# A change to a kernel

A Trainium2 kernel in Tile for eight cores. Each change is traced through the code before it is run; then its result is given, and at the end why.

## The inputs

From the reference program:

~~~python
kernel_name = 'mk_macaron_d2_jaxref_r8_4f1001'
~~~

The reference program's inputs, by name, type and shape, before any split over the cores:

~~~text
L0_attn_hidden_states: bfloat16 [4, 1024, 256]
L0_attn_Wq: bfloat16 [2048, 256]
L0_attn_bq: bfloat16 [2048]
L0_attn_Wk: bfloat16 [512, 256]
L0_attn_bk: bfloat16 [512]
L0_attn_Wv: bfloat16 [512, 256]
L0_attn_bv: bfloat16 [512]
L0_attn_Wo: bfloat16 [256, 2048]
L0_ffn_weight: bfloat16 [256, 256]
L0_ffn_bias: bfloat16 [256]
L1_attn_w_qkv: bfloat16 [256, 6144]
L1_attn_w_out: bfloat16 [2048, 256]
L1_ffn_Wr: bfloat16 [256, 1]
L1_ffn_br: bfloat16 [1]
L1_ffn_W1: bfloat16 [256, 1024]
L1_ffn_b1: bfloat16 [1024]
L1_ffn_W2: bfloat16 [1024, 256]
L1_ffn_b2: bfloat16 [256]
~~~

## The kernel

This version passes the check below. Lines that stand in the diff are not repeated here, as marked.

~~~python
from concourse import mybir, bass
from concourse.kernels.custom_comms.operand import DstId, get_peer_info, remote_transfer
from concourse.libnrt import PhysicalAddress
from concourse.masks import make_identity
from concourse.replica_groups import logical_to_physical_core_id
F32 = mybir.dt.float32
BF = mybir.dt.bfloat16
HF = mybir.dt.float16
AF = mybir.ActivationFunctionType
OP = mybir.AluOpType
AX = mybir.AxisListType
MAGIC = 12582912.0
POOL = mybir.EngineType.Pool
SC = 1.0 / 128.0**0.5
def input_shard_spec():
    return {
        "L0_attn_hidden_states": (("core_a", "core_b"), "hbm", None),
        "L1_attn_w_out": ("hbm", None),
    }
def kernel(tc, ins, outs):
    nc = tc.nc
    ins = {k: v.ap() for k, v in ins.items()}
    V, S, G, PE = nc.vector, nc.scalar, nc.gpsimd, nc.tensor
    with (
        tc.sbuf_pool(name="wp", bufs=1) as wp,
        tc.sbuf_pool(name="rot", bufs=2) as rot,
        tc.psum_pool(name="ps", bufs=2) as psS,
        tc.psum_pool(name="pm", bufs=4) as psM,
    ):
        bpc = tc.sbuf_pool(name="bp", bufs=1)
        bp = bpc.__enter__()
        def big():
# ... lines 33 to 71 stand in the diff
            for c in range(3):
                nc.sync.dma_start(
# ... lines 74 to 141 stand in the diff
            for i in range(8):
# ... lines 143 to 148 stand in the diff
                tp = mid(BF)
# ... lines 150 to 244 stand in the diff
                    r = arm.logical % 8
                    peer = PhysicalAddress.from_phys(logical_to_physical_core_id(arm.logical - r + (r ^ 1)))
                    info = get_peer_info(arm.pa, peer)
                    cc.remote_dma_fused(
                        [
                            remote_transfer(
                                dst_ids=[DstId(rid=peer.rid, pnc=peer.pnc)],
                                dma_engine_mask=info.peer_dma_mask,
                                remote_sem=cc.sems[k].sem,
                                src=src,
                                dst=dst,
                            )
# ... lines 257 to 263 stand in the diff
            vB = bp.tile([128, 4, 512], BF, name="vB")
            for j in range(4):
                kp = mid()
                for k in range(2):
                    PE.matmul(kp[:], yB[:, k, j * 128 : j * 128 + 128], wkvT[:, k, 0:512], start=k == 0, stop=False)
                PE.matmul(kp[:], onesb[0:1, :], bkr[:], start=False, stop=True)
                vp = mid()
                for k in range(2):
                    PE.matmul(vp[:], yB[:, k, j * 128 : j * 128 + 128], wkvT[:, k, 512:1024], start=k == 0, stop=False)
                PE.matmul(vp[:], onesb[0:1, :], bvr[:], start=False, stop=True)
                e = rot.tile([128, 512], BF, name="e")
                S.activation(e[:], kp[:], AF.Exp)
                V.tensor_scalar(e[:], e[:], 1.0, None, op0=OP.min)
                V.scalar_tensor_tensor(sk[:, j, :], kp[:], 0.0, e[:], op0=OP.max, op1=OP.add)
                S.copy(vB[:, j, :], vp[:])
            ksp = mid()
            for g in range(4):
                for j in range(4):
                    PE.matmul(ksp[:, g : g + 1], sk[:, j, g * 128 : g * 128 + 128], onesb[:, 0:1], start=j == 0, stop=j == 3)
            kvp = mid()
            for g in range(4):
                for j in range(4):
                    PE.matmul(
                        kvp[:, g * 128 : g * 128 + 128],
                        vB[:, j, g * 128 : g * 128 + 128],
                        sk[:, j, g * 128 : g * 128 + 128],
                        start=j == 0,
                        stop=j == 3,
                    )
            kvs = bp.tile([128, 516], F32, name="kvs")
# ... lines 294 to 349 stand in the diff
                V.scalar_tensor_tensor(cb[:].unsqueeze(2), mv[:, :, 0:1], -1.0, ca[:].unsqueeze(2), op0=OP.mult, op1=OP.mult)
                V.tensor_scalar(ca[:], ca[:], 1.0, None, op0=OP.add)
# ... lines 352 to 407 stand in the diff
            def qkT(h):
                qT = ep.tile([128, 1024], HF, name="qT", bufs=2)
                kT = ep.tile([128, 1024], HF, name="kT", bufs=2)
                for c, dst in ((0, qT), (1, kT)):
                    for hf in range(2):
                        pp = mid()
                        for k in range(2):
                            PE.matmul(pp[:], wqkv[:, k, c, h * 128 : h * 128 + 128], yTall[:, hf, k, :], start=k == 0, stop=k == 1)
                        V.tensor_copy(dst[:, hf * 512 : hf * 512 + 512], pp[:])
                return qT, kT
            def vproj(q):
                for kt in range(8):
                    pp = mid()
                    for k in range(2):
                        PE.matmul(
                            pp[:], yTall[:, kt // 4, k, (kt % 4) * 128 : (kt % 4) * 128 + 128],
                            wqkv[:, k, 2, q * 512 : q * 512 + 512], start=k == 0, stop=k == 1,
                        )
                    V.tensor_copy(vE[:, kt, q * 4 : q * 4 + 4, 0:128], pp[:].rearrange("p (a b) -> p a b", a=4))
            def scores(qT, kT):
                P = ep.tile([128, 8, 1024], BF, name="P", bufs=2)
                for kt in range(8):
                    sp = big()
                    for hf in range(2):
                        PE.matmul(sp[:, hf * 512 : hf * 512 + 512], kT[:, kt * 128 : kt * 128 + 128], qT[:, hf * 512 : hf * 512 + 512], start=True, stop=True)
                    S.activation(P[:, kt, :], sp[:], AF.Exp, bias=negc[:], scale=SC)
                return P
            sums = ep.tile([128, 8, 8], F32, name="sums")
            def av(h, P):
                for g0, n in ((0, 3), (3, 3), (6, 2)):
                    op_ = mid()
                    for i in range(n):
                        qt = g0 + i
                        for kt in range(8):
                            PE.matmul(op_[:, i * 129 : i * 129 + 129], P[:, kt, qt * 128 : qt * 128 + 128], vE[:, kt, h, :], start=kt == 0, stop=kt == 7)
                    ov = op_[:, 0 : n * 129].rearrange("p (a b) -> p a b", b=129)
                    V.tensor_copy(sums[:, h, g0 : g0 + n].unsqueeze(2), ov[:, :, 128:129])
                    rs = rot.tile([128, 3], F32, name="rs")
                    V.reciprocal(rs[:, 0:n], sums[:, h, g0 : g0 + n])
                    on = rot.tile([128, 3, 128], BF, name="on")
                    V.tensor_tensor(on[:, 0:n, :], ov[:, :, 0:128], rs[:, 0:n].unsqueeze(2).to_broadcast([128, n, 128]), op=OP.mult)
                    tp = mid(BF)
                    for i in range(n):
                        PE.transpose(tp[:, i * 128 : i * 128 + 128], on[:, i, :], idb[:])
                    V.tensor_copy(OT[:, h, g0 * 128 : (g0 + n) * 128], tp[:, 0 : n * 128])
            qk = qkT(0)
            vproj(0)
            prev = None
            for h in range(8):
                P = scores(*qk)
                if h < 7:
                    qk = qkT(h + 1)
                if h == 2:
                    vproj(1)
                if prev is not None:
                    av(h - 1, prev)
                prev = P
            av(7, prev)
            psend = ep.tile([128, 4, 256], F32, name="psend")
            for qt in range(4, 8):
                op_ = mid()
# ... lines 469 to 475 stand in the diff
                for h in range(8):
# ... lines 477 to 484 stand in the diff
~~~

## The check

Each version is built for the chip and then run in the instruction-level simulator with its race detector on. The run must end, and the outputs must be finite and agree with the reference within bounds. A version can fail by a data race, a semaphore race, a deadlock, NaN or inf, wrong values, a read of memory that it has not written, or a refusal by the build. The simulator fills memory that was never written with NaN and refuses most reads of bytes that still belong to an earlier tile. Tile gives a tile its slot at its first write; tiles of one tag take their slots in the order in which the code first writes them, while other ready work may be reordered; a deadlock over slots is found when the kernel is built. The race detector takes semaphore waits and drains, with what follows from them, as order. Queue order serves between TensorE's matmuls and transposes, except in the row-tile case below; on another engine it does not order a compute instruction's write after an earlier compute instruction's read, whatever the distance. It also counts as data races, when nothing orders them, two engines on one PSUM bank and 32-partition quadrant, reads included; two matmuls from different row tiles of one tiling mode into one bank and quadrant; and two Pool instructions in which different Q7 cores both read or both write the same 16 partitions, the cores being counted from each operand's start partition. A wait on an engine's compute instruction covers its earlier compute instructions. Most reads of SBUF or PSUM bytes last written under another tensor's name are refused, padding included.

## Change 1, to the kernel above

~~~diff
--- before.py
+++ after.py
@@ -33,39 +33,31 @@
             return psS.tile([128, 1024], F32, name="big")
         def mid(dt=F32):
             return psM.tile([128, 512 if dt == F32 else 1024], dt, name="mid")
-        x = rot.tile([128, 4, 256], F32, name="xn", bufs=3)
-        xin = wp.tile([128, 1024], BF, name="xin")
-        nc.sync.dma_start(out=xin[:], in_=ins["L0_attn_hidden_states"].flatten().rearrange("(p f) -> p f", p=128))
+        x_in = ins["L0_attn_hidden_states"].flatten().rearrange("(p j f) -> p j f", p=128, j=4)
+        xin = wp.tile([128, 4, 256], BF, name="xin")
+        nc.sync.dma_start(out=xin[:, 0:2], in_=x_in[:, 0:2])
+        nc.scalar.dma_start(out=xin[:, 2:4], in_=x_in[:, 2:4])
         wfn = bp.tile([128, 2, 256], BF, name="wfn")
-        nc.scalar.dma_start(out=wfn[:], in_=ins["L0_ffn_weight"].rearrange("(k p) d -> p k d", p=128))
-        wkn = bp.tile([128, 4, 256], BF, name="wkn")
-        nc.sync.dma_start(out=wkn[:], in_=ins["L0_attn_Wk"].rearrange("(k p) d -> p k d", p=128))
-        wvn = bp.tile([128, 4, 256], BF, name="wvn")
-        nc.scalar.dma_start(out=wvn[:], in_=ins["L0_attn_Wv"].rearrange("(k p) d -> p k d", p=128))
-        wqn = bp.tile([128, 16, 256], BF, name="wqn")
-        nc.sync.dma_start(out=wqn[:], in_=ins["L0_attn_Wq"].rearrange("(k p) d -> p k d", p=128))
-        won = bp.tile([128, 2, 2048], BF, name="won")
-        nc.scalar.dma_start(out=won[:], in_=ins["L0_attn_Wo"].rearrange("(k p) d -> p k d", p=128))
-        smalls = wp.tile([16, 128], BF, name="smalls")
-        nc.gpsimd.dma_start(out=smalls[:], in_=ins["L0_attn_bq"].rearrange("(k p) -> k p", p=128))
-        smallb1 = wp.tile([8, 128], BF, name="smallb1")
-        nc.gpsimd.dma_start(out=smallb1[:], in_=ins["L1_ffn_b1"].rearrange("(k p) -> k p", p=128))
-        smallwr = wp.tile([2, 128], BF, name="smallwr")
-        nc.gpsimd.dma_start(out=smallwr[:], in_=ins["L1_ffn_Wr"].rearrange("(k p) o -> k (p o)", p=128))
-        bkr = wp.tile([1, 512], BF, name="bkr")
-        nc.gpsimd.dma_start(out=bkr[:], in_=ins["L0_attn_bk"].unsqueeze(0))
-        bvr = wp.tile([1, 512], BF, name="bvr")
-        nc.gpsimd.dma_start(out=bvr[:], in_=ins["L0_attn_bv"].unsqueeze(0))
-        b2r = wp.tile([1, 256], BF, name="b2r")
-        nc.gpsimd.dma_start(out=b2r[:], in_=ins["L1_ffn_b2"].unsqueeze(0))
+        nc.sync.dma_start(out=wfn[:], in_=ins["L0_ffn_weight"].rearrange("(k p) d -> p k d", p=128))
         bfr = wp.tile([1, 256], BF, name="bfr")
-        nc.gpsimd.dma_start(out=bfr[:], in_=ins["L0_ffn_bias"].unsqueeze(0))
-        brr = wp.tile([1, 1], BF, name="brr")
-        nc.gpsimd.dma_start(out=brr[:], in_=ins["L1_ffn_br"].unsqueeze(0))
-        w1 = wp.tile([128, 2, 1024], BF, name="w1")
-        nc.sync.dma_start(out=w1[:], in_=ins["L1_ffn_W1"].rearrange("(k p) d -> p k d", p=128))
-        w2 = wp.tile([128, 8, 256], BF, name="w2")
-        nc.scalar.dma_start(out=w2[:], in_=ins["L1_ffn_W2"].rearrange("(k p) d -> p k d", p=128))
+        nc.scalar.dma_start(out=bfr[:], in_=ins["L0_ffn_bias"].unsqueeze(0))
+        def load(pool, name, shape, src, tag=None):
+            t = pool.tile(shape, BF, name=name, tag=tag or name)
+            nc.sync.dma_start(out=t[:], in_=src)
+            return t
+        wkn = load(bp, "wkn", [128, 4, 256], ins["L0_attn_Wk"].rearrange("(k p) d -> p k d", p=128))
+        wvn = load(bp, "wvn", [128, 4, 256], ins["L0_attn_Wv"].rearrange("(k p) d -> p k d", p=128))
+        bkr = load(wp, "bkr", [1, 512], ins["L0_attn_bk"].unsqueeze(0))
+        bvr = load(wp, "bvr", [1, 512], ins["L0_attn_bv"].unsqueeze(0))
+        smalls = load(wp, "smalls", [16, 128], ins["L0_attn_bq"].rearrange("(k p) -> k p", p=128))
+        wqn = load(bp, "wqn", [128, 16, 256], ins["L0_attn_Wq"].rearrange("(k p) d -> p k d", p=128), tag="t8b")
+        won = load(bp, "won", [128, 2, 2048], ins["L0_attn_Wo"].rearrange("(k p) d -> p k d", p=128), tag="t8")
+        smallb1 = load(wp, "smallb1", [8, 128], ins["L1_ffn_b1"].rearrange("(k p) -> k p", p=128))
+        smallwr = load(wp, "smallwr", [2, 128], ins["L1_ffn_Wr"].rearrange("(k p) o -> k (p o)", p=128))
+        brr = load(wp, "brr", [1, 1], ins["L1_ffn_br"].unsqueeze(0))
+        b2r = load(wp, "b2r", [1, 256], ins["L1_ffn_b2"].unsqueeze(0))
+        w1 = load(wp, "w1", [128, 2, 1024], ins["L1_ffn_W1"].rearrange("(k p) d -> p k d", p=128))
+        w2 = load(wp, "w2", [128, 8, 256], ins["L1_ffn_W2"].rearrange("(k p) d -> p k d", p=128))
         wqkv = wp.tile([128, 2, 3, 1024], BF, name="wqkv")
         half = nc.sync.partition_id() % 2
         for k in range(2):
@@ -74,68 +66,118 @@
                     out=wqkv[:, k, c, :],
                     in_=ins["L1_attn_w_qkv"][k * 128 : (k + 1) * 128, bass.ds(half * 1024 + c * 2048, 1024)],
                 )
-        wout = wp.tile([128, 8, 256], BF, name="wout")
-        nc.scalar.dma_start(out=wout[:], in_=ins["L1_attn_w_out"].rearrange("(k p) d -> p k d", p=128))
+        wout = load(wp, "wout", [128, 8, 256], ins["L1_attn_w_out"].rearrange("(k p) d -> p k d", p=128))
         idb = wp.tile([128, 128], BF, name="idb")
         make_identity(nc, idb[:])
+        nhalf = wp.tile([128, 8], F32, name="nhalf")
+        G.memset(nhalf[:], -0.5)
         idh = wp.tile([128, 128], HF, name="idh")
-        V.tensor_copy(idh[:], idb[:])
-        idf = wp.tile([128, 128], F32, name="idf")
-        V.tensor_copy(idf[:], idb[:])
+        G.tensor_copy(idh[:], idb[:])
         onesf = wp.tile([128, 128], F32, name="onesf")
-        V.memset(onesf[:], 1.0)
+        G.memset(onesf[:], 1.0)
         onesb = wp.tile([128, 128], BF, name="onesb")
-        V.memset(onesb[:], 1.0)
-        nhalf = wp.tile([128, 8], F32, name="nhalf")
-        V.memset(nhalf[:], -0.5)
+        G.memset(onesb[:], 1.0)
         phalf = wp.tile([128, 1], F32, name="phalf")
-        V.memset(phalf[:], 0.5)
-        eps6 = wp.tile([128, 1], F32, name="eps6")
-        V.memset(eps6[:], 1e-6)
+        G.memset(phalf[:], 0.5)
+        econst = wp.tile([128, 4], F32, name="econst")
+        G.memset(econst[:], 2.718281828459045)
+        magic = wp.tile([128, 1], F32, name="magic")
+        G.memset(magic[:], MAGIC)
+        kvrecv = wp.tile([128, 516], F32, name="kvrecv")
+        lallD = wp.tile([128, 1024], F32, name="lallD")
+        lallF = wp.tile([128, 1024], F32, name="lallF")
+        esD = wp.tile([128, 2], F32, name="esD")
+        esF = wp.tile([128, 2], F32, name="esF")
+        yTall = wp.tile([128, 2, 2, 512], HF, name="yTall")
+        precv = wp.tile([128, 4, 256], F32, name="precv")
+        ev = wp.tile([128, 4, 8, 256], BF, name="ev")
+        def ln_stats(x):
+            st = rot.tile([128, 4, 6], F32, name="st")
+            mv = rot.tile([128, 4, 2], F32, name="mv")
+            ve = rot.tile([128, 4], F32, name="ve")
+            rstd = rot.tile([128, 4], F32, name="rstd")
+            for j0 in (0, 2):
+                for j in (j0, j0 + 1):
+                    V.bn_stats(st[:, j, :], x[:, j, :])
+                    V.bn_aggr(mv[:, j, :], st[:, j, :])
+                V.tensor_scalar(ve[:, j0 : j0 + 2].unsqueeze(2), mv[:, j0 : j0 + 2, 1:2], 1e-5, None, op0=OP.add)
+                G.tensor_tensor(rstd[:, j0 : j0 + 2], ve[:, j0 : j0 + 2], nhalf[:, 0:2], op=OP.pow)
+            return mv, rstd
+        def ln_T(x, yT):
+            mv, rstd = ln_stats(x)
+            y = rot.tile([128, 4, 256], HF, name="y")
+            for j in range(4):
+                V.tensor_scalar(y[:, j, :], x[:, j, :], mv[:, j, 0:1], rstd[:, j : j + 1], op0=OP.subtract, op1=OP.mult)
+                tp = mid(HF)
+                for k in range(2):
+                    PE.transpose(tp[:, k * 128 : k * 128 + 128], y[:, j, k * 128 : k * 128 + 128], idh[:])
+                S.copy(yT[:, :, j * 128 : j * 128 + 128], tp[:, 0:256].rearrange("p (k t) -> p k t", k=2))
+            return mv, rstd
+        def ffnq_front(x):
+            mv, rstd = ln_stats(x)
+            xb = rot.tile([128, 4, 256], F32, name="xb", bufs=1)
+            G.tensor_tensor(xb[:], x[:], bfb[:].unsqueeze(1).to_broadcast([128, 4, 256]), op=OP.add)
+            xc = rot.tile([128, 4, 256], F32, name="xc", bufs=1)
+            am = rot.tile([128, 4], F32, name="am")
+            xs = rot.tile([128, 4], F32, name="xs")
+            qs = rot.tile([128, 4], F32, name="qs")
+            xq = rot.tile([128, 4, 256], BF, name="xq", bufs=1)
+            xqT = rot.tile([128, 4, 256], BF, name="xqT", bufs=1)
+            for j0 in (0, 2):
+                sl = slice(j0, j0 + 2)
+                for j in (j0, j0 + 1):
+                    V.tensor_scalar(xc[:, j, :], x[:, j, :], mv[:, j, 0:1], None, op0=OP.subtract)
+                V.tensor_reduce(am[:, sl], xc[:, sl, :], axis=AX.X, op=OP.max, apply_absolute_value=True)
+                V.tensor_tensor(am[:, sl], am[:, sl], rstd[:, sl], op=OP.mult)
+                V.tensor_scalar(xs[:, sl], am[:, sl], 1.0 / 127.0, 1e-12, op0=OP.mult, op1=OP.max)
+                V.reciprocal(qs[:, sl], xs[:, sl])
+                V.tensor_tensor(qs[:, sl], qs[:, sl], rstd[:, sl], op=OP.mult)
+                for j in (j0, j0 + 1):
+                    S.activation(xc[:, j, :], xc[:, j, :], AF.Identity, scale=qs[:, j : j + 1], bias=magic[:])
+                    V.tensor_scalar(xq[:, j, :], xc[:, j, :], MAGIC, 127.0, op0=OP.subtract, op1=OP.min)
+                    tp = mid(BF)
+                    for k in range(2):
+                        PE.transpose(tp[:, k * 128 : k * 128 + 128], xq[:, j, k * 128 : k * 128 + 128], idb[:])
+                    S.copy(xqT[:, j, :], tp[:, 0:256])
+            return xqT, xs, xb
+        def ffnq_back(xqT, xs, xb):
+            xn = rot.tile([128, 4, 256], F32, name="xn", bufs=3)
+            for j in range(4):
+                ap = mid()
+                for i, (k, hl) in enumerate(((0, 0), (1, 0), (0, 1), (1, 1))):
+                    PE.matmul(ap[:, 0:256], xqT[:, j, k * 128 : k * 128 + 128], wqT2[:, hl, k, :], start=i == 0, stop=i == 3)
+                V.scalar_tensor_tensor(xn[:, j, :], ap[:, 0:256], xs[:, j : j + 1], xb[:, j, :], op0=OP.mult, op1=OP.add)
+            return xn
+        bfb = wp.tile([128, 256], F32, name="bfb")
+        tp = mid()
+        PE.matmul(tp[:, 0:256], onesb[0:1, :], bfr[:], start=True, stop=True)
+        S.activation(bfb[:], tp[:, 0:256], AF.Copy, scale=0.5)
+        frontA = ffnq_front(xin)
         wam = wp.tile([128, 2], F32, name="wam")
         V.tensor_reduce(wam[:], wfn[:], axis=AX.X, op=OP.max, apply_absolute_value=True)
         wsc = wp.tile([128, 2], F32, name="wsc")
         V.tensor_scalar(wsc[:], wam[:], 1e-8, 1.0 / 127.0, op0=OP.max, op1=OP.mult)
         winv = wp.tile([128, 2], F32, name="winv")
         V.reciprocal(winv[:], wsc[:])
+        wscH = wp.tile([128, 2], F32, name="wscH")
+        V.tensor_scalar(wscH[:], wsc[:], 0.5, None, op0=OP.mult)
         wqf = bp.tile([128, 2, 256], F32, name="wqf")
-        wqi = bp.tile([128, 2, 256], BF, name="wqi")
+        whl = bp.tile([128, 2, 2, 256], BF, name="whl")
+        wqT2 = wp.tile([128, 2, 2, 256], BF, name="wqT2")
         for k in range(2):
             V.tensor_scalar(wqf[:, k, :], wfn[:, k, :], winv[:, k : k + 1], MAGIC, op0=OP.mult, op1=OP.add)
-        V.tensor_scalar(wqi[:], wqf[:], MAGIC, 127.0, op0=OP.subtract, op1=OP.min)
-        wqiT = wp.tile([128, 2, 256], BF, name="wqiT")
+            V.tensor_scalar(wqf[:, k, :], wqf[:, k, :], MAGIC, 127.0, op0=OP.subtract, op1=OP.min)
+            V.tensor_scalar(wqf[:, k, :], wqf[:, k, :], wscH[:, k : k + 1], None, op0=OP.mult)
+        V.tensor_copy(whl[:, 0], wqf[:])
+        V.tensor_tensor(whl[:, 1], wqf[:], whl[:, 0], op=OP.subtract)
         tp = mid(BF)
-        for ko in range(2):
-            for kd in range(2):
-                PE.transpose(tp[:, kd * 256 + ko * 128 : kd * 256 + ko * 128 + 128], wqi[:, ko, kd * 128 : kd * 128 + 128], idb[:])
-        V.tensor_copy(wqiT[:].rearrange("p a b -> p (a b)"), tp[:, 0:512])
-        diag = bp.tile([128, 2, 128], F32, name="diag")
-        wsb = wp.tile([128, 256], F32, name="wsb")
-        tp = mid()
-        for k in range(2):
-            V.tensor_scalar(diag[:, k, :], idf[:], wsc[:, k : k + 1], None, op0=OP.mult)
-            PE.matmul(tp[:, k * 128 : k * 128 + 128], onesf[:], diag[:, k, :], start=True, stop=True)
-        V.tensor_copy(wsb[:], tp[:, 0:256])
-        bfb = wp.tile([128, 256], F32, name="bfb")
-        tp = mid()
-        PE.matmul(tp[:, 0:256], onesb[0:1, :], bfr[:], start=True, stop=True)
-        V.tensor_scalar(bfb[:], tp[:, 0:256], 0.5, None, op0=OP.mult)
-        brb = wp.tile([128, 1], F32, name="brb")
-        tp = mid()
-        PE.matmul(tp[:, 0:1], onesb[0:1, :], brr[:], start=True, stop=True)
-        V.tensor_copy(brb[:], tp[:, 0:1])
-        bq = wp.tile([128, 16], F32, name="bq")
-        bq1 = wp.tile([128, 16], F32, name="bq1")
-        b1 = wp.tile([128, 8], F32, name="b1")
-        wrr = wp.tile([128, 2, 128], BF, name="wrr")
-        tp = mid(BF)
-        PE.transpose(tp[:, 0:16], smalls[:], idb[0:16, 0:16])
-        PE.transpose(tp[:, 16:24], smallb1[:], idb[0:8, 0:8])
-        PE.transpose(tp[:, 24:26], smallwr[:], idb[0:2, 0:2])
-        V.tensor_copy(bq[:], tp[:, 0:16])
-        V.tensor_scalar(bq1[:], tp[:, 0:16], 1.0, None, op0=OP.add)
-        V.tensor_copy(b1[:], tp[:, 16:24])
-        V.tensor_copy(wrr[:], tp[:, 24:26].unsqueeze(2).to_broadcast([128, 2, 128]))
+        for hl in range(2):
+            for ko in range(2):
+                for kd in range(2):
+                    o = hl * 512 + kd * 256 + ko * 128
+                    PE.transpose(tp[:, o : o + 128], whl[:, hl, ko, kd * 128 : kd * 128 + 128], idb[:])
+        V.tensor_copy(wqT2[:].rearrange("p a b c -> p (a b c)"), tp[:])
+        x = ffnq_back(*frontA)
         wkvT = bp.tile([128, 2, 1024], BF, name="wkvT")
         for kd in range(2):
             tp = mid(BF)
@@ -143,6 +185,12 @@
                 src = wkn if i < 4 else wvn
                 PE.transpose(tp[:, i * 128 : i * 128 + 128], src[:, i % 4, kd * 128 : kd * 128 + 128], idb[:])
             S.copy(wkvT[:, kd, :], tp[:])
+        bq = wp.tile([128, 16], F32, name="bq")
+        bq1 = wp.tile([128, 16], F32, name="bq1")
+        tp = mid(BF)
+        PE.transpose(tp[:, 0:16], smalls[:], idb[0:16, 0:16])
+        V.tensor_copy(bq[:], tp[:, 0:16])
+        V.tensor_scalar(bq1[:], tp[:, 0:16], 1.0, None, op0=OP.add)
         wqT = bp.tile([128, 2, 2048], BF, name="wqT")
         for q in range(2):
             for kd in range(2):
@@ -150,95 +198,52 @@
                 for i in range(8):
                     PE.transpose(tp[:, i * 128 : i * 128 + 128], wqn[:, q * 8 + i, kd * 128 : kd * 128 + 128], idb[:])
                 S.copy(wqT[:, kd, q * 1024 : q * 1024 + 1024], tp[:])
-        woT = bp.tile([128, 16, 256], BF, name="woT")
-        for q in range(4):
+        def prep_late():
+            woT = bp.tile([128, 16, 256], BF, name="woT", tag="t8b")
+            for q in range(4):
+                tp = mid(BF)
+                for i in range(4):
+                    for ko in range(2):
+                        h = q * 4 + i
+                        PE.transpose(tp[:, i * 256 + ko * 128 : i * 256 + ko * 128 + 128], won[:, ko, h * 128 : h * 128 + 128], idb[:])
+                S.copy(woT[:, q * 4 : q * 4 + 4, :].rearrange("p a b -> p (a b)"), tp[:])
+            brb = wp.tile([128, 1], F32, name="brb")
+            tp = mid()
+            PE.matmul(tp[:, 0:1], onesb[0:1, :], brr[:], start=True, stop=True)
+            S.copy(brb[:], tp[:, 0:1])
+            b1 = wp.tile([128, 8], F32, name="b1")
+            wrr = wp.tile([128, 2, 128], BF, name="wrr")
             tp = mid(BF)
-            for i in range(4):
-                for ko in range(2):
-                    h = q * 4 + i
-                    PE.transpose(tp[:, i * 256 + ko * 128 : i * 256 + ko * 128 + 128], won[:, ko, h * 128 : h * 128 + 128], idb[:])
-            S.copy(woT[:, q * 4 : q * 4 + 4, :].rearrange("p a b -> p (a b)"), tp[:])
-        ssq = wp.tile([128, 2], F32, name="ssq")
-        junk = bp.tile([128, 2, 1024], BF, name="junk")
-        for c in range(2):
-            S.activation(junk[:], wqkv[:, :, c, :], AF.Square, accum_out=ssq[:, c : c + 1])
-        tp = mid()
-        PE.matmul(tp[:, 0:2], onesf[:], ssq[:], start=True, stop=True)
-        sst = wp.tile([128, 2], F32, name="sst")
-        V.tensor_copy(sst[:], tp[:, 0:2])
-        negc = wp.tile([128, 1], F32, name="negc")
-        V.tensor_tensor(negc[:], sst[:, 0:1], sst[:, 1:2], op=OP.mult)
-        G.tensor_tensor(negc[:], negc[:], phalf[:], op=OP.pow)
-        V.tensor_scalar(negc[:], negc[:], -3.2 / 1024.0, None, op0=OP.mult)
-        kvrecv = wp.tile([128, 516], F32, name="kvrecv")
-        lallD = wp.tile([128, 1032], F32, name="lallD")
-        lallF = wp.tile([128, 1032], F32, name="lallF")
-        yTall = wp.tile([128, 2, 2, 512], HF, name="yTall")
-        precv = wp.tile([128, 4, 256], F32, name="precv")
-        ev = nc.dram_tensor("ev", [8, 128, 1024], BF).ap()
-        V.tensor_copy(x[:].rearrange("p a b -> p (a b)"), xin[:])
-        def ln_stats(x):
-            st = rot.tile([128, 4, 6], F32, name="st")
-            mv = rot.tile([128, 4, 2], F32, name="mv")
-            ve = rot.tile([128, 4], F32, name="ve")
-            rstd = rot.tile([128, 4], F32, name="rstd")
-            for j in range(4):
-                V.bn_stats(st[:, j, :], x[:, j, :])
-                V.bn_aggr(mv[:, j, :], st[:, j, :])
-            V.tensor_scalar(ve[:].unsqueeze(2), mv[:, :, 1:2], 1e-5, None, op0=OP.add)
-            G.tensor_tensor(rstd[:], ve[:], nhalf[:, 0:4], op=OP.pow)
-            return mv, rstd
-        def ln_T(x, yT):
-            mv, rstd = ln_stats(x)
-            y = rot.tile([128, 4, 256], HF, name="y")
-            tp = mid(HF)
-            for j in range(4):
-                V.tensor_scalar(y[:, j, :], x[:, j, :], mv[:, j, 0:1], rstd[:, j : j + 1], op0=OP.subtract, op1=OP.mult)
+            PE.transpose(tp[:, 16:24], smallb1[:], idb[0:8, 0:8])
+            PE.transpose(tp[:, 24:26], smallwr[:], idb[0:2, 0:2])
+            S.copy(b1[:], tp[:, 16:24])
+            S.copy(wrr[:], tp[:, 24:26].unsqueeze(2).to_broadcast([128, 2, 128]))
+            sel = wp.tile([32, 16, 128], BF, name="sel")
+            sel0 = wp.tile([32, 16], F32, name="sel0")
+            G.tensor_tensor(sel0[:], idb[0:32, 0:16], idb[0:32, 16:32], op=OP.add)
+            G.tensor_copy(sel[:], sel0[:].unsqueeze(2).to_broadcast([32, 16, 128]))
+            return woT, brb, b1, wrr, sel
+        def prep_shift():
+            ssq = wp.tile([128, 2, 2], F32, name="ssq")
+            for c in range(2):
                 for k in range(2):
-                    PE.transpose(tp[:, k * 512 + j * 128 : k * 512 + j * 128 + 128], y[:, j, k * 128 : k * 128 + 128], idh[:])
-            V.tensor_copy(yT[:, 0, :], tp[:, 0:512])
-            S.copy(yT[:, 1, :], tp[:, 512:1024])
-            return mv, rstd
-        def ffnq(x):
-            mv, rstd = ln_stats(x)
-            xc = rot.tile([128, 4, 256], F32, name="xc", bufs=1)
-            am = rot.tile([128, 4], F32, name="am")
-            xs = rot.tile([128, 4], F32, name="xs")
-            qs = rot.tile([128, 4], F32, name="qs")
-            for j in range(4):
-                V.tensor_scalar(xc[:, j, :], x[:, j, :], mv[:, j, 0:1], None, op0=OP.subtract)
-            V.tensor_reduce(am[:], xc[:], axis=AX.X, op=OP.max, apply_absolute_value=True)
-            V.tensor_tensor(am[:], am[:], rstd[:], op=OP.mult)
-            V.tensor_scalar(xs[:], am[:], 1.0 / 127.0, 1e-12, op0=OP.mult, op1=OP.max)
-            V.reciprocal(qs[:], xs[:])
-            V.tensor_tensor(qs[:], qs[:], rstd[:], op=OP.mult)
-            V.tensor_scalar(xs[:], xs[:], 0.5, None, op0=OP.mult)
-            xb = rot.tile([128, 4, 256], F32, name="xb", bufs=1)
-            G.tensor_tensor(xb[:], x[:], bfb[:].unsqueeze(1).to_broadcast([128, 4, 256]), op=OP.add)
-            xq = rot.tile([128, 4, 256], BF, name="xq", bufs=1)
-            tp = mid(BF)
-            for j in range(4):
-                V.tensor_scalar(xc[:, j, :], xc[:, j, :], qs[:, j : j + 1], MAGIC, op0=OP.mult, op1=OP.add)
-                V.tensor_scalar(xq[:, j, :], xc[:, j, :], MAGIC, 127.0, op0=OP.subtract, op1=OP.min)
-                for k in range(2):
-                    PE.transpose(tp[:, k * 512 + j * 128 : k * 512 + j * 128 + 128], xq[:, j, k * 128 : k * 128 + 128], idb[:])
-            xqT = rot.tile([128, 2, 512], BF, name="xqT", bufs=1)
-            V.tensor_copy(xqT[:, 0, :], tp[:, 0:512])
-            S.copy(xqT[:, 1, :], tp[:, 512:1024])
-            t = rot.tile([128, 4, 256], F32, name="xc", bufs=1)
-            for j in range(4):
-                ap = mid()
-                for k in range(2):
-                    PE.matmul(ap[:, 0:256], xqT[:, k, j * 128 : j * 128 + 128], wqiT[:, k, :], start=k == 0, stop=k == 1)
-                V.scalar_tensor_tensor(t[:, j, :], ap[:, 0:256], xs[:, j : j + 1], wsb[:], op0=OP.mult, op1=OP.mult)
-            xn = rot.tile([128, 4, 256], F32, name="xn", bufs=3)
-            V.tensor_tensor(xn[:], t[:], xb[:], op=OP.add)
-            return xn
+                    junk = rot.tile([128, 1024], BF, name="e2")
+                    S.activation(junk[:], wqkv[:, k, c, :], AF.Square, accum_out=ssq[:, k, c : c + 1])
+            tp = mid()
+            for k in range(2):
+                PE.matmul(tp[:, 0:2], onesf[:], ssq[:, k, :], start=k == 0, stop=k == 1)
+            sst = wp.tile([128, 2], F32, name="sst")
+            S.copy(sst[:], tp[:, 0:2])
+            negc = wp.tile([128, 1], F32, name="negc")
+            G.tensor_tensor(negc[:], sst[:, 0:1], sst[:, 1:2], op=OP.mult)
+            G.tensor_tensor(negc[:], negc[:], phalf[:], op=OP.pow)
+            G.tensor_scalar(negc[:], negc[:], -3.2 / 1024.0, 0.0, op0=OP.mult, op1=OP.add)
+            return negc
         groups = [list(range(8))]
         with tc.collective(
             replica_groups=groups,
-            shared_outs=[kvrecv[:], lallD[:], lallF[:], yTall[:], precv[:], ev],
-            sems=6,
+            shared_outs=[kvrecv[:], lallD[:], lallF[:], esD[:], esF[:], yTall[:], precv[:], ev[:]],
+            sems=11,
         ) as cc:
             def p2p(k, dst, src):
                 for arm in tc.SwitchCoreId([POOL], n=128):
@@ -257,7 +262,7 @@
                         ]
                     )
                 cc.wait_inc(cc.sems[k], 16, acquire=[dst])
-            x = ffnq(x)
+            G.memset(ev[:], 0.0)
             yB = bp.tile([128, 2, 512], HF, name="yB")
             ln_T(x, yB)
             sk = bp.tile([128, 4, 512], BF, name="sk")
@@ -294,56 +299,105 @@
             V.tensor_copy(kvs[:, 512:516], ksp[:, 0:4])
             V.tensor_copy(kvs[:, 0:512], kvp[:])
             p2p(0, kvrecv[:], kvs[:])
+            woT, brb, b1, wrr, sel = prep_late()
             sq = bp.tile([128, 16, 512], BF, name="sq")
-            for h in range(16):
-                qp = mid()
-                for k in range(2):
-                    PE.matmul(qp[:], wqT[:, k, h * 128 : h * 128 + 128], yB[:, k, :], start=k == 0, stop=k == 1)
-                e = rot.tile([128, 512], BF, name="e")
-                S.activation(e[:], qp[:], AF.Exp, bias=bq[:, h : h + 1])
+            for h in range(0, 16, 2):
+                qp = big()
+                e = rot.tile([128, 1024], BF, name="e2")
+                for i in range(2):
+                    for k in range(2):
+                        PE.matmul(qp[:, i * 512 : i * 512 + 512], wqT[:, k, (h + i) * 128 : (h + i) * 128 + 128], yB[:, k, :], start=k == 0, stop=k == 1)
+                    S.activation(e[:, i * 512 : i * 512 + 512], qp[:, i * 512 : i * 512 + 512], AF.Exp, bias=bq[:, h + i : h + i + 1])
                 V.tensor_scalar(e[:], e[:], 1.0, None, op0=OP.min)
-                V.scalar_tensor_tensor(sq[:, h, :], qp[:], bq1[:, h : h + 1], e[:], op0=OP.add, op1=OP.max)
+                for i in range(2):
+                    V.scalar_tensor_tensor(
+                        sq[:, h + i, :], qp[:, i * 512 : i * 512 + 512], bq1[:, h + i : h + i + 1], e[:, i * 512 : i * 512 + 512], op0=OP.add, op1=OP.max
+                    )
             kvT = bp.tile([128, 4, 128], BF, name="kvT")
-            ksr = bp.tile([128, 4, 128], BF, name="ksr")
-            kss = bp.tile([128, 4], F32, name="kss")
-            V.tensor_tensor(kss[:], kvs[:, 512:516], kvrecv[:, 512:516], op=OP.add)
-            V.tensor_copy(ksr[:], kss[:].unsqueeze(2).to_broadcast([128, 4, 128]))
+            ksc = bp.tile([128, 4], BF, name="ksc")
+            V.tensor_tensor(ksc[:], kvs[:, 512:516], kvrecv[:, 512:516], op=OP.add)
             V.tensor_tensor(kvT[:].rearrange("p a b -> p (a b)"), kvs[:, 0:512], kvrecv[:, 0:512], op=OP.add)
-            M = bp.tile([128, 16, 256], BF, name="M")
-            sqn = sq
-            for h in range(16):
-                if h % 2 == 0:
-                    mp = mid()
-                    for hh in range(2):
-                        PE.matmul(mp[:, hh * 256 : hh * 256 + 256], kvT[:, h // 4, :], woT[:, h + hh, :], start=True, stop=True)
-                    V.tensor_copy(M[:, h : h + 2, :].rearrange("p a b -> p (a b)"), mp[:])
-                np_ = mid()
-                PE.matmul(np_[:], ksr[:, h // 4, :], sq[:, h, :], start=True, stop=True)
-                rn = bp.tile([128, 512], F32, name="rn", bufs=2)
-                S.activation(rn[:], np_[:], AF.Ln, bias=eps6[:])
-                S.activation(rn[:], rn[:], AF.Exp, scale=-1.0)
-                V.tensor_tensor(sqn[:, h, :], sq[:, h, :], rn[:], op=OP.mult)
+            nT = mid()
+            for j in range(4):
+                for h in range(16):
+                    PE.matmul(nT[:, j * 16 + h : j * 16 + h + 1], sq[:, h, j * 128 : j * 128 + 128], ksc[:, h // 4 : h // 4 + 1], start=True, stop=True)
+            nr = bp.tile([128, 4, 16], F32, name="nr")
+            V.tensor_scalar(nr[:].rearrange("p a b -> p (a b)"), nT[:, 0:64], 1e-6, None, op0=OP.add)
+            V.reciprocal(nr[:], nr[:])
+            rhl = bp.tile([128, 4, 32], BF, name="rhl")
+            V.tensor_copy(rhl[:, :, 0:16], nr[:])
+            V.tensor_tensor(rhl[:, :, 16:32], nr[:], rhl[:, :, 0:16], op=OP.subtract)
+            tp = mid(BF)
+            for j in range(4):
+                PE.transpose(tp[0:32, j * 128 : j * 128 + 128], rhl[:, j, :], idb[:])
+            rT = bp.tile([32, 512], BF, name="rT")
+            V.tensor_copy(rT[:], tp[0:32, 0:512])
+            M = bp.tile([128, 16, 256], BF, name="M", tag="t8")
+            for h in range(0, 16, 2):
+                mp = mid()
+                for hh in range(2):
+                    PE.matmul(mp[:, hh * 256 : hh * 256 + 256], kvT[:, h // 4, :], woT[:, h + hh, :], start=True, stop=True)
+                S.copy(M[:, h : h + 2, :].rearrange("p a b -> p (a b)"), mp[:])
             xB = rot.tile([128, 4, 256], F32, name="xn", bufs=3)
+            acc = [mid() for _ in range(4)]
+            for h in range(0, 16, 2):
+                rb = big()
+                for i in range(2):
+                    PE.matmul(rb[:, i * 512 : i * 512 + 512], sel[:, h + i, :], rT[:], start=True, stop=True)
+                V.tensor_tensor(sq[:, h : h + 2, :], sq[:, h : h + 2, :], rb[:].rearrange("p (a b) -> p a b", a=2), op=OP.mult)
+                for i in range(2):
+                    for j in range(4):
+                        PE.matmul(acc[j][:, 0:256], sq[:, h + i, j * 128 : j * 128 + 128], M[:, h + i, :], start=h + i == 0, stop=h + i == 15)
             for j in range(4):
-                op_ = mid()
-                for h in range(16):
-                    PE.matmul(op_[:, 0:256], sqn[:, h, j * 128 : j * 128 + 128], M[:, h, :], start=h == 0, stop=h == 15)
-                V.tensor_tensor(xB[:, j, :], x[:, j, :], op_[:, 0:256], op=OP.add)
+                V.tensor_tensor(xB[:, j, :], x[:, j, :], acc[j][:, 0:256], op=OP.add)
             x = xB
-            x = ffnq(x)
-            def moe(x, lall, semk, out_dt):
+            x = ffnq_back(*ffnq_front(x))
+            negc = prep_shift()
+            def moe(x, lall, es, sem0, last):
                 yT = rot.tile([128, 2, 512], HF, name="yT")
                 mv, rstd = ln_T(x, yT)
                 lp = mid()
                 for k in range(2):
                     PE.matmul(lp[:], wrr[:, k, :], yT[:, k, :], start=k == 0, stop=k == 1)
-                lc = mid()
+                V.tensor_scalar(lall[:, 0:512], lp[:], brb[:], None, op0=OP.add)
+                p2p(sem0, lall[:, 512:1024], lall[:, 0:512])
+                lcp = mid()
                 for j in range(4):
                     for k in range(2):
-                        PE.matmul(lc[:, j : j + 1], yT[:, k, j * 128 : j * 128 + 128], wrr[:, k, 0:1], start=k == 0, stop=k == 1)
-                V.tensor_scalar(lall[:, 0:512], lp[:], brb[:], None, op0=OP.add)
-                V.tensor_scalar(lall[:, 512:516], lc[:, 0:4], brb[:], None, op0=OP.add)
-                p2p(semk, lall[:, 516:1032], lall[:, 0:516])
+                        PE.matmul(lcp[:, j : j + 1], yT[:, k, j * 128 : j * 128 + 128], wrr[:, k, 0:1], start=k == 0, stop=k == 1)
+                lc = rot.tile([128, 4], F32, name="lc")
+                V.tensor_scalar(lc[:], lcp[:, 0:4], brb[:], None, op0=OP.add)
+                hT = rot.tile([128, 8, 512], BF, name="hT", bufs=1)
+                for f in range(8):
+                    hp = mid()
+                    for k in range(2):
+                        PE.matmul(hp[:], w1[:, k, f * 128 : f * 128 + 128], yT[:, k, :], start=k == 0, stop=k == 1)
+                    S.activation(hT[:, f, :], hp[:], AF.Gelu, bias=b1[:, f : f + 1])
+                cnt = rot.tile([128, 2, 4], F32, name="cnt")
+                nm = rot.tile([128, 2], F32, name="nm")
+                jk = rot.tile([128, 512], BF, name="jk")
+                for hf in range(2):
+                    V.reduce_max(nm[:, hf : hf + 1], lall[:, hf * 512 : hf * 512 + 512], axis=AX.X)
+                    for i in range(4):
+                        V.tensor_scalar(
+                            jk[:], lall[:, hf * 512 : hf * 512 + 512], lc[:, i : i + 1], None,
+                            op0=OP.is_gt, op1=OP.add, accum_out=cnt[:, hf, i : i + 1],
+                        )
+                nmx = rot.tile([128, 1], F32, name="nmx")
+                V.tensor_tensor(nmx[:], nm[:, 0:1], nm[:, 1:2], op=OP.max)
+                e4 = rot.tile([128, 4], F32, name="e4")
+                V.tensor_scalar(e4[:], lc[:], nmx[:], None, op0=OP.subtract)
+                G.tensor_tensor(e4[:], econst[:], e4[:], op=OP.pow)
+                rk = rot.tile([128, 4], F32, name="rk")
+                V.tensor_tensor(rk[:], cnt[:, 0, :], cnt[:, 1, :], op=OP.add)
+                em = rot.tile([128, 4], F32, name="em")
+                V.scalar_tensor_tensor(em[:], rk[:], 127.5, e4[:], op0=OP.is_lt, op1=OP.mult)
+                es1 = rot.tile([128, 1], F32, name="es1")
+                V.reduce_sum(es1[:], em[:], axis=AX.X)
+                dp = mid()
+                PE.matmul(dp[:, 0:1], onesf[:], es1[:], start=True, stop=True)
+                V.tensor_copy(es[:, 0:1], dp[:, 0:1])
+                p2p(sem0 + 1, es[:, 1:2], es[:, 0:1])
                 ca = rot.tile([128, 4], F32, name="ca")
                 cb = rot.tile([128, 4], F32, name="cb")
                 V.tensor_scalar(ca[:], rstd[:], 0.5, None, op0=OP.mult)
@@ -352,56 +406,54 @@
                 base = rot.tile([128, 4, 256], F32, name="base", bufs=1)
                 for j in range(4):
                     V.tensor_scalar(base[:, j, :], x[:, j, :], ca[:, j : j + 1], cb[:, j : j + 1], op0=OP.mult, op1=OP.add)
-                nm = rot.tile([128, 2], F32, name="nm")
-                V.reduce_max(nm[:, 0:1], lall[:, 0:512], axis=AX.X)
-                V.reduce_max(nm[:, 1:2], lall[:, 516:1028], axis=AX.X)
-                nmx = rot.tile([128, 1], F32, name="nmx")
-                V.tensor_tensor(nmx[:], nm[:, 0:1], nm[:, 1:2], op=OP.max)
-                V.tensor_scalar(nmx[:], nmx[:], -1.0, None, op0=OP.mult)
-                e8 = rot.tile([128, 8], F32, name="e8")
-                S.activation(e8[:, 0:4], lall[:, 512:516], AF.Exp, bias=nmx[:])
-                S.activation(e8[:, 4:8], lall[:, 1028:1032], AF.Exp, bias=nmx[:])
-                cnt = rot.tile([128, 2, 8], F32, name="cnt")
-                jk = rot.tile([128, 512], BF, name="jk")
-                for i in range(8):
-                    col = 512 + i if i < 4 else 1028 + i - 4
-                    for hf in range(2):
-                        V.tensor_scalar(
-                            jk[:], lall[:, hf * 516 : hf * 516 + 512], lall[:, col : col + 1], None,
-                            op0=OP.is_gt, op1=OP.add, accum_out=cnt[:, hf, i : i + 1],
-                        )
-                rk = rot.tile([128, 8], F32, name="rk")
-                V.tensor_tensor(rk[:], cnt[:, 0, :], cnt[:, 1, :], op=OP.add)
-                em = rot.tile([128, 8], F32, name="em")
-                V.scalar_tensor_tensor(em[:], rk[:], 127.5, e8[:], op0=OP.is_lt, op1=OP.mult)
-                es = rot.tile([128, 1], F32, name="es")
-                V.reduce_sum(es[:], em[:], axis=AX.X)
-                dp = mid()
-                PE.matmul(dp[:, 0:1], onesf[:], es[:], start=True, stop=True)
                 rd = rot.tile([128, 1], F32, name="rd")
-                V.reciprocal(rd[:], dp[:, 0:1])
+                V.tensor_tensor(rd[:], es[:, 0:1], es[:, 1:2], op=OP.add)
+                V.reciprocal(rd[:], rd[:])
                 wt = rot.tile([128, 4], F32, name="wt")
-                V.tensor_scalar(wt[:], em[:, 0:4], rd[:], 0.5, op0=OP.mult, op1=OP.mult)
-                hT = rot.tile([128, 8, 512], BF, name="hT", bufs=1)
-                for f in range(8):
-                    hp = mid()
-                    for k in range(2):
-                        PE.matmul(hp[:], w1[:, k, f * 128 : f * 128 + 128], yT[:, k, :], start=k == 0, stop=k == 1)
-                    S.activation(hT[:, f, :], hp[:], AF.Gelu, bias=b1[:, f : f + 1])
-                xo = rot.tile([128, 4, 256], out_dt, name="xn" if out_dt == F32 else "xo", bufs=3 if out_dt == F32 else 1)
+                V.tensor_scalar(wt[:], em[:], rd[:], 0.5, op0=OP.mult, op1=OP.mult)
+                if last:
+                    xo = rot.tile([128, 4, 256], BF, name="xo", bufs=1)
+                else:
+                    xo = rot.tile([128, 4, 256], F32, name="xn", bufs=3)
                 for j in range(4):
                     op_ = mid()
                     for f in range(8):
                         PE.matmul(op_[:, 0:256], hT[:, f, j * 128 : j * 128 + 128], w2[:, f, :], start=f == 0, stop=False)
                     PE.matmul(op_[:, 0:256], onesb[0:1, :], b2r[:], start=False, stop=True)
                     V.scalar_tensor_tensor(xo[:, j, :], op_[:, 0:256], wt[:, j : j + 1], base[:, j, :], op0=OP.mult, op1=OP.add)
+                    if last:
+                        for arm in tc.SwitchCoreId([POOL], n=128):
+                            r = arm.logical % 8
+                            root = PhysicalAddress.from_phys(logical_to_physical_core_id(arm.logical - r))
+                            info = get_peer_info(arm.pa, root)
+                            n = bin(info.peer_dma_mask).count("1")
+                            cc.remote_dma_fused(
+                                [
+                                    remote_transfer(
+                                        dst_ids=[DstId(rid=root.rid, pnc=root.pnc)],
+                                        dma_engine_mask=info.peer_dma_mask,
+                                        remote_sem=cc.sems[sem0 + 2 + j].sem,
+                                        src=xo[:, j, :],
+                                        dst=ev[:, j, r, :],
+                                    )
+                                ]
+                            )
+                            if r == 0:
+                                tot = 0
+                                for q in range(8):
+                                    pq = PhysicalAddress.from_phys(logical_to_physical_core_id(arm.logical + q))
+                                    tot += bin(get_peer_info(pq, root).peer_dma_mask).count("1")
+                                cc.wait_inc(cc.sems[sem0 + 2 + j], tot, acquire=[ev[:, j]])
+                        nc.sync.dma_start(
+                            out=outs[0].ap().flatten().rearrange("(r p j f) -> j p r f", r=8, p=128, j=4)[j], in_=ev[:, j]
+                        )
                 return xo
-            x = moe(x, lallD, 1, F32)
+            x = moe(x, lallD, esD, 1, False)
             bpc.__exit__(None, None, None)
             epc = tc.sbuf_pool(name="ep", bufs=1, reuse_waits="tile")
             ep = epc.__enter__()
             ln_T(x, yTall[:, 0])
-            p2p(2, yTall[:, 1], yTall[:, 0])
+            p2p(3, yTall[:, 1], yTall[:, 0])
             vE = ep.tile([128, 8, 8, 129], BF, name="vE")
             V.memset(vE[:, :, :, 128:129].rearrange("p a b c -> p (a b) c"), 1.0)
             OT = ep.tile([128, 8, 1024], BF, name="OT")
@@ -469,7 +521,7 @@
                 for h in range(8):
                     PE.matmul(op_[:, 0:256], OT[:, h, qt * 128 : qt * 128 + 128], wout[:, h, :], start=h == 0, stop=h == 7)
                 V.tensor_copy(psend[:, qt - 4, :], op_[:, 0:256])
-            p2p(3, precv[:], psend[:])
+            p2p(4, precv[:], psend[:])
             xE = rot.tile([128, 4, 256], F32, name="xn", bufs=3)
             for qt in range(4):
                 op_ = mid()
@@ -477,8 +529,5 @@
                     PE.matmul(op_[:, 0:256], OT[:, h, qt * 128 : qt * 128 + 128], wout[:, h, :], start=h == 0, stop=h == 7)
                 V.tensor_tensor(xE[:, qt, :], x[:, qt, :], op_[:, 0:256], op=OP.add)
             V.tensor_tensor(xE[:], xE[:], precv[:], op=OP.add)
-            xo = moe(xE, lallF, 4, BF)
-            cc.remote_dma_broadcast_einops(ev, xo[:].rearrange("p a b -> p (a b)"), remote_sem=cc.sems[5], repeat="R p f -> S R p f")
-            cc.wait_inc(cc.sems[5], 16, acquire=[ev])
-            nc.sync.dma_start(out=outs[0].ap().flatten().rearrange("(r p f) -> r p f", r=8, p=128), in_=ev)
+            moe(xE, lallF, esF, 5, True)
             epc.__exit__(None, None, None)
~~~

### Trace

1. Inventory, in diff order.
 - Loads: `xin` becomes `[128, 4, 256]` BF, filled by two queues; a `load` helper puts the weights on sync. `wqn`/`woT` share tag `t8b`, and `won`/`M` share `t8`.
 - Constants move to Pool; `econst` and `magic` are new. `ev` moves from DRAM to SBUF (`wp`, 16384 B per partition); `esD` and `esF` are new; `lallD`/`lallF` shrink to 1024 columns.
 - `ffnq` splits into front and back, with hi/lo weights `whl` and `wqT2`.
 - `prep_late` and `prep_shift` are new; `sel`/`sel0` feed a 32-row matmul.
 - Collective: shared outs gain `esD` and `esF`, and `ev` becomes `ev[:]`; sems go from 6 to 11. `G.memset(ev[:], 0.0)` is new inside it.
 - Attention D: `big` pairs, `nT`, `rhl`, `rT`, and four `acc` banks held together.
 - `moe`: two exchanges per call, and at the end writes to the group's core 0.
 - Tail: the broadcast is removed.

2. Front half values. `wqf` holds integers, then `wscH` multiplies by half the row scale. `whl[:, 0]` is the bf16 part and `whl[:, 1]` the remainder. At hl=1, kd=1, ko=1 the offset is 512+256+128=896, ending at 1024, which matches `tp` BF and `wqT2` as (hl, kd, out). The back half computes `ap*xs + xb`, with `xb = x + 0.5*bias`. The old form was `ap * (0.5 xs) * wsb + xb`, so the halves agree. `xqT[:, j, k*128...]` matches its copy from `tp[:, 0:256]`. `wqT2` is written before `ffnq_back(*frontA)`.

3. Are tag reuses safe? `won` is read only in `prep_late`, and `M` is first written after it. `wqn` is read only for `wqT`, before `woT` is first written. Tile makes each later write wait on the release, and code order has every reader first. No cycle appears.

4. PSUM: `big` is 4096 B (2 banks) × 2 and `mid` is 1 bank × 4, so 8 banks. Do four live `acc` tiles starve anything? They are first written at h=0 after the last `mp`, and each trip through h=14 takes only `big()`. `xB` then releases them before the next `mid`. Each `acc[j]` group has its own bank, start at head 0 and stop at head 15. The `nT` matmuls are single-shot columns (last j=3, h=15, column 63), so clearing the bits loses nothing. No slot deadlock.

5. Reciprocal broadcast: `sel0` row i has a 1 at h=i or h=i-16, so `sel[:, h, :]` against `rT` adds the hi row h and lo row h+16. `rT` is `[32, 512]` from `tp[0:32, 0:512]`, all written by four transposes. The K=32 matmuls all start at partition 0, one row tile. These values match the old normalisation without its Ln/Exp.

6. Space. `wp` sums to about 75008 B: `ev` 16384, `wqkv` 12288, `lall*` 8192, `w1`, `w2`, `wout`, `yTall`, `precv`, `sel` 4096 each, the rest small. `rot` is about 58176 B: `xn` 12288, `hT` 8192, `y`, `yT`, `xb`, `xc`, `e2`, `base` 4096 each, others. `ep` is 8192+16512+16384+32768+256+4096=78208, more than `bp` at about 69000. Total is about 211392, against 212992 for the roughly 208 KiB that the Trainium skill's SBUF page calls usable on trn2. It fits by about 1600 B, closely.

7. Router: `lc` against `lall` halves 0:512 and 512:1024 counts over 1024 tokens, as before. Each core sums its own four columns, and `es[:, 0:1] + es[:, 1:2]` adds the peer. `nmx` covers both halves, so both cores use one maximum. `econst ** e4` is e to a nonpositive power on Pool, in SBUF. No PSUM operand reaches Pool: `sst` is copied by ScalarE first.

8. Semaphores: kv is 0; `moe` D uses 1 and 2; `yTall` 3; `psend` 4; `moe` F uses 5, 6 and 7 to 10. That is 11, each waited once. The last four expect `tot`, the sum of the eight senders' mask bits. A total over all senders can be met only when all have landed.

9. Layout: `"(r p j f) -> j p r f"[j]` is `[128, 8, 256]`, matching `ev[:, j]`. Sender r writes `ev[:, j, r, :]`, so senders do not overlap. Non-root cores never receive, and output the memset's zeros. Whether their outputs are compared is not printed.

10. Who else writes core 0's `ev`? `G.memset(ev[:], 0.0)` runs on every core, core 0 included. The old DRAM `ev` had no local write. Question: what orders core 0's memset before, say, core 6's `dst=ev[:, 0, 6, :]`?
 - Core 0's own transfer sits behind the memset in code order on Pool, which gives it a possible path.
 - Core 1 exchanges with core 0 by `p2p(0, ...)`, where `r ^ 1` gives 1. That transfer sits behind the memset in code order on Pool, which gives core 1 a possible path.
 - Core 6 exchanges only with 7; cores 2 and 3, and 4 and 5, likewise. Every `p2p` uses `r ^ 1`. No printed semaphore goes from core 0 to cores 2 to 7 after the memset.

11. Could the collective's own readiness signal close it? The signal concerns entry: `shared_outs=[..., ev[:]]` is declared in the `with`, and the memset is traced after it. A signal sent at entry does not cover a later Pool write. The other shared outs do not meet this: `kvrecv` and `precv` have no local write, and `lall`, `es` and `yTall` are written locally only in the half that the peer does not write. Distance in time (the memset is at the start, the sends at the end) is not order.

12. Weighing. Arithmetic, slots, PSUM and semaphore counts close; space is tight but fits. The uncovered pair is core 0's `G.memset(ev[:], 0.0)` against the transfers from cores 2 to 7 into the same bytes. If the unseen readiness signal fires after the memset, the version should pass. On the printed lines nothing orders them, so a data race is expected, ahead of any question about zeros on other cores.

Verdict before the run: it fails with a data race (chance of passing: 42 in 100).

### Result

The version failed with a data race.

~~~text
concourse.bass_interp.WorkerRaceCondition: Worker process crashed during simulation: 1 (exit code 1)
Worker 1 raised bass_rust.RaceCondition: Multi-core race on ev_179: prior op issued by core 0, current op issued by core 3 (detected on core 0)
WRITE(ev_179) without proper synchronization with prior op WRITE(ev_179) which is core 0 Pool instruction #17, but this WRITE is only synchronized with core 0 Pool instructions through #4.
Prior Instruction I-371 :  PL Memset wait:S[DMAHOSTGEN0_88]>=16 out=[dt.bfloat16@ev_179_set:[[8192, 128], [1, 8192]]] mode=Const constant=0  update:S[Pool_88]++1 layer=timed_kernel
Current Instruction I-3571 :  PL RemoteDMAHostgenTriggerAnt wait:S[monotonic_255]>=R[Pool_monotonic_255_cnt] out=[dt.bfloat16@ev_179_set+768:[[8192, 128], [1, 256]]] in=[dt.bfloat16@xo_3550_set:[[1024, 128], [1, 256]]] local_sem_update=SyncUpdate(sync_type='semaphore', id=112, ant_name='DMAHOSTGEN0_88', update_mode='sem-add-imm', update_value=16, update_reg=None) dma_engine_masks=[65535] alu_ops=[0] n_srcs=[1] n_dsts=[1] dst_core_ids=[4] dst_routing_ids=[0] dst_write_sems=[108] dst_write_sem_names=['collective_7_88'] src_core_ids=[256] src_read_sems=[256] src_read_sem_names=['']  layer=timed_k [cut]
Prior Instruction Traceback:
File "kernel.py", line 265, in kernel
G.memset(ev[:], 0.0)
Current Instruction Traceback:
File "kernel.py", line 532, in kernel
moe(xE, lallF, esF, 5, True)
File "kernel.py", line 430, in moe
cc.remote_dma_fused(
~~~

## Trying a fix

Steps 10 and 11 found it. Prior instruction #17 is core 0's `G.memset(ev[:], 0.0)`, I-371; the current one is core 3's send I-3571, at offset 768 (j 0, r 3), ordered only after core 0's Pool #4. The memset must precede the collective's readiness signal.

~~~diff
--- before.py
+++ after.py
@@ -92,4 +92,5 @@
         precv = wp.tile([128, 4, 256], F32, name="precv")
         ev = wp.tile([128, 4, 8, 256], BF, name="ev")
+        G.memset(ev[:], 0.0)
         def ln_stats(x):
             st = rot.tile([128, 4, 6], F32, name="st")
@@ -263,5 +264,4 @@
                     )
                 cc.wait_inc(cc.sems[k], 16, acquire=[dst])
-            G.memset(ev[:], 0.0)
             yB = bp.tile([128, 2, 512], HF, name="yB")
             ln_T(x, yB)
~~~

With the memset traced before the collective that declares `ev[:]`, core 0's readiness signal should wait for it, and every sender waits for that signal. Slots, semaphore counts and space stay as they were; the other shared outs have no such local write. The risk is that the signal ignores earlier local writes, or that the seven non-root outputs of zeros are compared, which the race hid. Passing is more likely than not. Chance of passing: 80 in 100.

The patched version passed the check.

The pass confirms that the memset, once moved ahead of the `with`, leaves no unordered write to `ev`; it was not run on a chip. The patch cures the fault and keeps the SBUF `ev`, its zeros and the sends to core 0. It gives up only the memset's place inside the collective. The run does not show whether the zeros on the other cores are compared. No other printed shared out needs mending.

## Why change 1 failed

The rule comes from the message: a peer's write must be ordered after the owner's earlier write to the same bytes. `acquire=[ev[:, j]]` orders only core 0's own later reads and writes, nothing in a sender. Before the change `ev` was a DRAM tensor that no core wrote locally ahead of the broadcast, so no such pair existed. That entry to the collective supplies the order after the patch is an inference from the pass, since no printed line shows it.

On a chip no harm is shown: the memset is issued near the start and the sends come at the very end, so only the checker objects.

The trace in hindsight. The forecast of a data race was right, and steps 10 and 11 decided it. What Pool #4 is does not appear, so step 11 rested partly on an inference about the entry signal.

The patched version passes with the same layout, sends, totals and `ev` size. That settles the doubts of step 6 (space, about 1600 B left) and step 8 (`tot`). On step 9 it shows that the zeros on non-root cores do not fail the check, not whether they are compared. The case left open in step 12, a readiness signal after the memset, is ruled out by the failing run.

To carry over. When a buffer that peers write gains a local initial write, check that the write precedes collective entry, or that a signal which its owner sends after the write orders every sender's write. Exchanges between other pairs, and the owner's own `wait_inc`, do not order those senders.
